# A change to a kernel

A Trainium2 kernel in raw Bass. Each change is traced through the code before it is run; then its result is given, and at the end why.

## The inputs

From the reference program:

~~~python
kernel_name = 'mk_perceiver_d1_seqx_r2_9c17eb'
~~~

The reference program's inputs, by name, type and shape:

~~~text
x: float32 [4, 128, 512]
ctx_1024: float32 [4, 2048, 512]
fside_1x1xSxS2_0: float32 [1, 1, 128, 2048]
L0_xattn_Wq: float32 [512, 512]
L0_xattn_Wk: float32 [512, 512]
L0_xattn_Wv: float32 [512, 512]
L0_xattn_Wo: float32 [512, 512]
L0_attn_lower_bound: float32 [512]
L0_attn_attn_norm_w: float32 [512]
L0_attn_w_i: float32 [512, 512]
L0_attn_w_f: float32 [512, 512]
L0_attn_w_g: float32 [512, 512]
L0_attn_g_norm_w: float32 [512]
L0_attn_w_o: float32 [512, 512]
L0_attn_mlp_norm_w: float32 [512]
L0_attn_w_gate: float32 [2816, 512]
L0_attn_w_down: float32 [512, 1408]
L0_ffn_Wr: float32 [512, 8]
L0_ffn_br: float32 [8]
L0_ffn_W1: float32 [8, 512, 2048]
L0_ffn_b1: float32 [8, 2048]
L0_ffn_W2: float32 [8, 2048, 512]
L0_ffn_b2: float32 [8, 512]
~~~

## The kernel

This version passes the check below. Parts that the changes do not touch are left out, as marked.

~~~python
from contextlib import ExitStack
import concourse.bass as bass
from concourse import mybir
F32 = mybir.dt.float32
F32R = mybir.dt.float32r
BF16 = mybir.dt.bfloat16
I32 = mybir.dt.int32
U32 = mybir.dt.uint32
ALU = mybir.AluOpType
ACT = mybir.ActivationFunctionType
AX = mybir.AxisListType
P = 128
B = 4
D = 512
DT = D // P
KEYS = 2048
HEADS = 16
DH = D // HEADS
QUAD = P // DH
QUADS = B * DT
# ... lines 21 to 25 left out
CHUNKS = KEYS // CHUNK
BANK = 512
EXPERTS = 8
HID = 2048
HT = HID // P
STACKS = 4
WIDTHS = (192, 176, 160, 128, 128, 128, 128, 128)
SLOTS = max(WIDTHS)
# ... lines 34 to 36 left out
COLS = {"i": DT * D, "f": DT * D, "g": DT * D, "o": DT * D, "gate": DT * 2 * INNER, "down": IT * D}
FIRST = {mat: sum(COLS[m] for m in MATS[:i]) for i, mat in enumerate(MATS)}
# ... lines 39 to 51 left out
    def __init__(self, sem, keys, by=1):
        self.sem, self.by, self.turn = sem, by, 0
        self.keys = [key if isinstance(key, tuple) else (key,) for key in keys]
        self.value = {key: (i + 1) * by for i, key in enumerate(self.keys)}
    def at(self, *key):
        return self.sem, self.value[key]
    def made(self, *key):
        assert self.keys[self.turn] == key, (self.keys[self.turn], key)
        self.turn += 1
        return self.sem, self.by
class Steps:
    def __init__(self, sem):
        self.sem, self.count = sem, 0
    def made(self):
        self.count += 1
        return self.sem, 1
    def last(self):
        return self.sem, self.count
class Ring:
    def __init__(self, banks, first=0):
        self.banks, self.turn, self.of = banks, first, {}
        self.freed = {w: None for w in banks}
    def take(self, use, freed):
        w = self.banks[self.turn % len(self.banks)]
        self.turn += 1
        return w, self.hold(w, use, freed)
    def restart(self):
        self.turn = 0
    def hold(self, w, use, freed):
        before, self.freed[w], self.of[use] = self.freed[w], freed, w
        return before
# ... lines 83 to 86 left out
        self.first = {mat: min(p for p, (m, _) in enumerate(self.pieces) if m == mat) for mat in mats}
# ... lines 88 to 96 left out
def perceiver_block(nc, a, out):
    with ExitStack() as life:
        def sb(name, shape, dt, stack=life):
            return stack.enter_context(nc.sbuf_tensor(name, shape, dt))
        def sem(name):
            return life.enter_context(nc.semaphore(name))
        def events(name, keys, by=1):
            return Events(sem(name), list(keys), by)
        psum = life.enter_context(nc.psum_tensor("psum", [P, 8, BANK], F32))
        ident = sb("ident", [P, P], F32)
# ... lines 107 to 109 left out
        x1 = sb("x1", [P, B, D], F32)
# ... lines 111 to 161 left out
        rows = lambda w: w.rearrange("(k p) n -> p k n", p=P)
# ... lines 163 to 183 left out
        def quarter(j, at=0):
            first = (j + at) % QUAD * DH
# ... lines 186 to 271 left out
        def projected_tiles(b):
            order = [("keys", c, m) for c in range(CHUNKS) for m in range(DT if c < CHUNKS - 1 else DT - 1)]
# ... lines 274 to 284 left out
        def tensor_attention(pe):
            def project_key_tile(b, c, m, ks=range(DT)):
                number, half = CHUNKS * b + c, c % 2
                if ks[0] == 0:
                    w, free = work.take(("keys", b, c, m), keys_copied.at(b, c, m))
# ... lines 290 to 301 left out
            def project_value_tile(b, kt, ks=range(DT)):
                half, t = kt // VTILES % 2, kt % VTILES
                if ks[0] == 0:
                    w, free = work.take(("values", b, kt), values_copied(b, kt))
# ... lines 306 to 317 left out
            def join_sums(b):
                window = WINDOWS[b]
                columns = len(window.sums)
                w, free = work.take(("mean", b), mean_ready.at(b))
# ... lines 322 to 325 left out
            def project_queries():
                for t in range(B):
                    w, free = work.take(("x", t), x_copied.at(t))
# ... lines 329 to 335 left out
                for g in range(DT):
                    w, free = work.take(("q", g), q_scaled.at(g))
# ... lines 338 to 345 left out
            def score(n, j, c):
# ... lines 347 to 350 left out
                w, free = scores.take((n, j, c), biased.at(n, j, c))
# ... lines 352 to 389 left out
            def turn_sums(n):
                w, free = (scores.take(("sums", n), sums_copied.at(n)) if n < QUADS - 1 else
# ... lines 392 to 462 left out
        def vector_attention(dve):
# ... lines 464 to 558 left out
            def ternary_step(b, tile):
                window = WINDOWS[b]
                if window.sum_at <= tile < window.sum_at + len(window.sums):
                    column = tile - window.sum_at
                    mat, part = window.sums[column]
                    width = COLS[mat] // window.parts
                    lo = (window.first[mat] + 1) * window.size + part * width
# ... lines 566 to 780 left out
        def sync_attention(sp):
# ... lines 782 to 801 left out
            def load_stack(n, j):
                place = stack_place(n, j)
# ... lines 804 to 814 left out
            def ternary_step(b, tile):
                window = WINDOWS[b]
                if tile == window.load_at:
                    sp.wait_ge(*turned.at(DT * b - 1, LAST))
                    for mat in window.mats:
                        source = rows(a[f"w_{mat}_t"])
                        lo = (window.first[mat] + 1) * window.size
# ... lines 822 to 824 left out
                for half, store_at in window.stores:
                    if tile == store_at:
                        count, size = len(window.pieces) // 2, window.size
                        first = half * count
                        lo = FIRST[window.mats[0]] + first * size
# ... lines 830 to 882 left out
        GATE_AT, STACKED = (16, 8, 0), 24
# ... lines 884 to 906 left out
        b1_all = sb("b1_all", [P, EXPERTS, HT], F32, region_2)
        b2_raw = sb("b2_raw", [STACKED, D], F32, region_2)
        b2_stack = sb("b2_stack", [STACKED, D], F32R, region_2)
        gate_stack = sb("gate_stack", [P, B, STACKED], F32R, region_2)
        iota_e = sb("iota_e", [P, EXPERTS], F32, region_2)
        later_e = sb("later_e", [P, EXPERTS], F32, region_2)
        allowed = sb("allowed", [P, EXPERTS], F32, region_2)
        iota_s = sb("iota_s", [P, SLOTS], F32, region_2)
        token = sb("token", [P, B * EXPERTS], F32, region_2)
        token_halves = sb("token_halves", [P, 2, B], F32, region_2)
        token_parts = sb("token_parts", [P, B, 2], BF16, region_2)
        before = sb("before", [P, P], BF16, region_2)
# ... lines 919 to 926 left out
        GROUPS = ((0, BANK), (BANK, BANK), (2 * BANK, INNER - 2 * BANK))
        SHARED = 1
        z_tiles = tuple(range(k0, min(k0 + QUAD, IT)) for k0 in range(0, IT, QUAD))
        Z_BY_VECTOR = 1
        ROW = D + 4
# ... lines 932 to 938 left out
        xm = sb("xm", [P, B, ROW], F32)
# ... lines 940 to 943 left out
        tokens = range(B)
# ... lines 945 to 994 left out
        last = QUADS - 1
# ... lines 996 to 1005 left out
        def tensor_recurrence(pe, turn_pair, multiply_pair, turn_sums, add_attention, add_attention_early):
            def take(use, *freed):
                w, free = eight.take(use, freed)
                if free is None:
                    ring = scores if w in scores.banks else work
                    free = (ring.freed[w] if w in ring.banks else weighted.at(last),)
                for one in free:
                    pe.wait_ge(*one)
                return w
# ... lines 1015 to 1054 left out
            def multiply_up(b, i):
                lo, count = GROUPS[i]
# ... lines 1057 to 1203 left out
        def vector_recurrence(dve, move_pair, spread_sums, copy_sums, finish, add_attention):
# ... lines 1205 to 1268 left out
            def swish_up(b, i):
                lo, count = GROUPS[i]
                part = z[:, b, lo:lo + count]
                dve.wait_ge(*up_sigmoid.at(b, i))
                dve.scalar_tensor_tensor(part, psum[:, eight.of["gate", b, i], 0:count], tok[:, 2, b:b + 1], part,
                                         ALU.mult, ALU.mult).then_inc(*up_swished.made(b, i))
            def gate_up(b, i):
                lo, count = GROUPS[i]
# ... lines 1277 to 1425 left out
        def scalar_recurrence(act, raise_head, move_pair):
# ... lines 1427 to 1467 left out
            def sigmoid_up(b, i):
                lo, count = GROUPS[i]
# ... lines 1470 to 1490 left out
            def copy_x2(b):
                act.wait_ge(*x2_turned.at(b))
                act.copy(xmT[:, :, tokens_of(b)],
                         psum[:, eight.of["x", b], :].rearrange("p (k t) -> p k t", k=DT)).then_inc(
# ... lines 1495 to 1604 left out
        def gpsimd_recurrence(pool):
            own = gpsimd_own
            def root(key, b, eps, width=D):
# ... lines 1608 to 1610 left out
                pool.tensor_scalar(dst, dst, 1.0 / width, eps, ALU.mult, ALU.add).then_inc(*own.made())
# ... lines 1612 to 1626 left out
            def least_centred(b):
                pool.wait_ge(*row_measured.at(1, b))
                pool.tensor_scalar(scalars("centred")[:, b:b + 1], meanvar[:, b, 1:2], 1e-6 * (1.0 + 1e-6),
                                   1e-6 * 1e-6 * 1e-5, ALU.mult, ALU.add).then_inc(*own.made())
            def least(key, b):
                dst = scalars(key)[:, b:b + 1]
                pool.wait_ge(*squared.at(key, b))
                pool.tensor_scalar(dst, dst, 1e-6 / D, 1e-6 * 1e-6, ALU.mult, ALU.add).then_inc(*own.made())
            def spread_rows(layer, b, rstd):
                pool.wait_ge(*row_measured.at(layer, b))
                pool.tensor_scalar(rstd, meanvar[:, b, 1:2], 1.0, 1e-5, ALU.mult, ALU.add).then_inc(*own.made())
# ... lines 1638 to 1655 left out
            def spread_quantum(b):
                pool.wait_ge(*quantum_ready.at("a", b))
                pool.tensor_copy(spread[:, b, :], scalars("a_quantum")[:, b:b + 1].broadcast_to([P, P])).then_inc(
# ... lines 1659 to 1678 left out
            def join_residual(b):
                pool.wait_ge(*o_added.at(b))
                pool.tensor_tensor(x1[:, b, :], x1[:, b, :], resid[:, b, :], ALU.add).then_inc(*x1_joined.made(b))
            def gate_up(b):
                lo, count = GROUPS[SHARED]
# ... lines 1684 to 1687 left out
            def split_b2():
                pool.wait_ge(*route_in.at("b2", GATE_AT[-1]))
                pool.tensor_copy(b2_stack[:, :], b2_raw[:, :]).then_inc(*own.made())
# ... lines 1691 to 1793 left out
        def sync_recurrence(sp, store_quad):
            lo, hi = FIRST["gate"], FIRST["down"]
            sp.wait_ge(*keys_projected.at(B - 1, CHUNKS - 1, DT - 1))
            sp.wait_ge(*ternary_stored.at(B - 1, 1))
            sp.dma_start(ternary[:, 0:lo], ternary_dram[:, 0:lo]).then_inc(*ternary_in.made("recurrence"))
            sp.wait_ge(*scored.at(last, QUAD - 1, UNITS - 1))
            sp.wait_ge(*attended_stored.at(QUADS - DT - 1))
            sp.dma_start(wo_sb[:, :, :], rows(a["wo"])).then_inc(*attended_in.made("wo"))
# ... lines 1802 to 1804 left out
            for n, key in enumerate(("attn_norm", "g_norm", "mlp_norm")):
                sp.dma_start(gains[:, n, :], a[key].rearrange("(o d) -> o d", o=1).broadcast_to([P, D])).then_inc(
# ... lines 1807 to 1809 left out
            sp.dma_start(ternary[:, lo:hi], ternary_dram[:, lo:hi]).then_inc(*wq_in.made("gate"))
# ... lines 1811 to 1818 left out
            sp.dma_start(br[:, :], a["br"].rearrange("(o e) -> o e", o=1).broadcast_to([P, EXPERTS])).then_inc(
                *route_in.made("br"))
            sp.dma_start(b1_all[:, :, :], a["b1_t"]).then_inc(*route_in.made("b1"))
            for at in GATE_AT:
                sp.dma_start(b2_raw[at:at + EXPERTS, :], a["b2"]).then_inc(*route_in.made("b2", at))
            for b in tokens:
                sp.wait_ge(*row_normed.at(2, b))
                sp.dma_start(xm_dram[b * P:(b + 1) * P, 0:D], xm[:, b, 0:D]).then_inc(*rows_out.made(b))
        h_high = sb("h_high", [P, HT, P], F32R)
        xg = sb("xg", [P, 2, 2, ROW], F32)
        xT = sb("xT", [P, 2, DT, SLOTS], F32)
# ... lines 1830 to 1835 left out
        b1 = sb("b1", [P, EXPERTS, HT], F32)
        b1_at = sb("b1_at", [P, EXPERTS, HT, EXPERTS], F32)
        apart = sb("apart", [P, B, 2], F32)
        onehot = sb("onehot", [P, 2 * B, EXPERTS], F32)
        gate = sb("gate", [P, B, EXPERTS], F32)
        gate_second = sb("gate_second", [P, B, EXPERTS], F32)
        gateT = sb("gateT", [STACKED, B * P], F32R)
        chosen = sb("chosen", [P, B, EXPERTS], BF16)
        keys_e = sb("keys_e", [P, EXPERTS], F32)
        ranked = sb("ranked", [P, EXPERTS], F32)
        order = sb("order", [P, EXPERTS], U32)
        order_f = sb("order_f", [P, EXPERTS], F32)
        over = sb("over", [P, EXPERTS], F32)
        load = sb("load", [P, 1], I32)
        same = sb("same", [P, EXPERTS, EXPERTS], F32)
        place = sb("place", [P, B, EXPERTS], F32)
        place_in = sb("place_in", [P, B, EXPERTS], F32)
# ... lines 1853 to 1858 stand in the diff
        out_rows = out.rearrange("b s d -> (b s) d")
        JOBS = [(r, 0, width) for r, width in enumerate(WIDTHS)]
        MAIN = len(JOBS)
        for r, width in enumerate(WIDTHS):
            JOBS += [(r, lo, min(P, B * P - lo)) for lo in range(width, B * P, P)]
        def tiles_of(q):
            width = JOBS[q][2]
# ... lines 1866 to 1873 stand in the diff
        each = range(len(JOBS))
        with_tiles = [(q, st) for q in each for st, _ in tiles_of(q)]
        wides = [q for q in each if wide(q)]
        pieces = [(q, i) for q in each for i in range(PIECES)]
        weights_in = [events(f"piece{i}_in", pieces[i::PLACES], 16) for i in range(PLACES)]
        narrows = [q for q in each if not wide(q)]
        HALVES_OF = [(j, s) for j in range(DT) for s in range(2)]
        high_made, low_made = (events(name, [(q, *half) for q in narrows for half in HALVES_OF])
                               for name in ("high_made", "low_made"))
        h_high_made, h_low_made = (events(name, [(q, g) for q in narrows for g in range(DT)])
                                   for name in ("h_high_made", "h_low_made"))
# ... lines 1885 to 1893 stand in the diff
        hidden_a = events("hidden_a", [(q, h) for q in each for h in range(1, HT, 2)])
        w2_used = events("w2_used", [(q, j) for q in each for j in range(DT - 1)])
        y_done = events("y_done", [(q, k) for q in each for k in range(DT if wide(q) else 1)])
        yT_v = events("yT_v", [(q, k) for q in wides for k in range(0, DT, 2)])
        yT_a = events("yT_a", [(q, k) for q in wides for k in range(1, DT, 2)])
        y_turned = events("y_turned", [(q, st) for q in wides for st, _ in tiles_of(q)])
# ... lines 1900 to 1908 stand in the diff
            return weights_in[place_of(q, i)].at(q, i)
        def rows_of(s):
            return slice(2 * s, 2 * s + 2)
        def last_tile(q):
            return tiles_of(q)[-1][0]
        def hidden_ready(q, h):
            return (hidden_a if h % 2 else hidden_v).at(q, h)
        def y_place(q, k):
            return psum[:, y_banks.of[q, k], 0:JOBS[q][2]]
        def tensor_experts(pe):
            pe.wait_ge(*routed_v.at("chosen"))
# ... lines 1920 to 1931 left out
            mm.then_inc(*routed_t.made("places"))
            def find_rows(q):
                w, free = spare_banks.take(("ids", q), ids_ready.at(q))
                pe.wait_ge(*picks.at(q))
                if free:
                    pe.wait_ge(*free)
                for st, count in tiles_of(q):
                    for b in tokens:
                        mm = pe.matmul(psum[0:count, w, 2 * st:2 * st + 2], pick[:, b, st * P:st * P + count],
                                       token_parts[:, b, :], start=(b == 0), stop=(b == B - 1))
                mm.then_inc(*ids_done.made(q))
            def turn_rows(q):
                for st, count in tiles_of(q):
                    w, free = spare_banks.take(("rows", q, st), rows_ready_v.at(q) if st else rows_ready_a.at(q))
                    if st == 0:
                        pe.wait_ge(*gathered.at(q, last_tile(q)))
                    if free:
                        pe.wait_ge(*free)
                    for k in range(DT):
                        mm = pe.transpose(psum[:, w, k * P:k * P + count], xg[0:count, q % 2, st, k * P:(k + 1) * P],
                                          ident[0:count, 0:count])
                    mm.then_inc(*rows_turned.made(q, st))
            def hidden_tile(q, h):
                width, piece = JOBS[q][2], place_of(q, h // 4)
# ... lines 1956 to 1962 stand in the diff
                if free:
                    pe.wait_ge(*free)
                for k in range(DT):
                    mm = pe.matmul(psum[:, w, 0:width], wring[piece][:, k, h % 4 * P:(h % 4 + 1) * P],
                                   xT[:, q % 2, k, 0:width], start=(k == 0), stop=(k == DT - 1))
                mm.then_inc(*hidden_done.made(q, h))
            def output_wide(q):
                width = JOBS[q][2]
                for k in range(DT):
                    _, free = y_banks.take((q, k), (yT_a if k % 2 else yT_v).at(q, k))
                    pe.wait_ge(*free)
# ... lines 1974 to 1984 left out
            def output_narrow(q):
                width = JOBS[q][2]
                w, free = y_banks.take((q, 0), y_ready_a.at(q))
                pe.wait_ge(*free)
                for h in range(HT):
# ... lines 1990 to 1997 left out
                    mm = pe.matmul(psum[0:width, w, :], h_low[:, h, 0:width], high, start=False, stop=(h == HT - 1))
                    if h % 4 == 3 and h < HT - 1:
                        mm.then_inc(*w2_used.made(q, h // 4))
                mm.then_inc(*y_done.made(q, 0))
            def turn_output(q):
                pe.wait_ge(*yT_v.at(q, DT - 2))
                pe.wait_ge(*yT_a.at(q, DT - 1))
                for st, count in tiles_of(q):
                    w, free = spare_banks.take(("y", q, st), y_ready_v.at(q) if st else y_ready_a.at(q))
                    pe.wait_ge(*free)
                    for k in range(DT):
# ... lines 2009 to 2014 stand in the diff
                    turn_rows(first)
                for q in range(first, end):
# ... lines 2017 to 2024 stand in the diff
                    if wide(q):
# ... lines 2026 to 2044 stand in the diff
                with pe.If_cmp(fullest, 0, "IS_GT"):
                    jobs(MAIN, len(JOBS))
        def vector_experts(dve):
            own = vector_own
            dve.wait_ge(*constants.at("router"))
            dve.wait_ge(*own.last())
            dve.tensor_tensor(apart[:, :, 0], best[:, :, 1], best[:, :, 0],
                              ALU.subtract).then_inc(*routed_v.made("apart"))
            dve.tensor_copy(xm[:, :, D:D + 2], best_at[:, :, 0:2]).then_inc(*own.made())
            dve.wait_ge(*own.last())
            for i in range(2):
                marked = dve.tensor_tensor(
                    onehot[:, i * B:(i + 1) * B, :],
                    iota_e[:, :].rearrange("p (o e) -> p o e", o=1).broadcast_to([P, B, EXPERTS]),
                    xm[:, :, D + i:D + i + 1].broadcast_to([P, B, EXPERTS]), ALU.is_equal)
            marked.then_inc(*own.made())
            dve.wait_ge(*own.last())
            dve.tensor_tensor(chosen[:, :, :], onehot[:, 0:B, :], onehot[:, B:2 * B, :],
                              ALU.add).then_inc(*routed_v.made("chosen"))
            dve.wait_ge(*routed_a.at("second"))
            dve.tensor_scalar(apart[:, :, 0], apart[:, :, 1], 1.0, None, ALU.add).then_inc(*own.made())
            dve.wait_ge(*own.last())
            dve.reciprocal(xm[:, :, D + 2], apart[:, :, 0]).then_inc(*own.made())
            dve.wait_ge(*own.last())
# ... lines 2069 to 2107 stand in the diff
                    marked = dve.tensor_scalar(pick[:, b, 0:width], iota_s[:, 0:width], float(lo),
                                               place_r[:, b, r:r + 1], ALU.add, ALU.is_equal)
                marked.then_inc(*picks.made(q))
            def copy_ids(q):
                w = spare_banks.of["ids", q]
                if q >= IDS:
                    dve.wait_ge(*scattered.at(q - IDS, last_tile(q - IDS)))
                dve.wait_ge(*ids_done.at(q))
                for st, count in tiles_of(q):
                    summed = dve.tensor_scalar(row_id[0:count, q % IDS, st:st + 1], psum[0:count, w, 2 * st:2 * st + 1],
# ... lines 2118 to 2124 stand in the diff
                                    psum[:, spare_banks.of["rows", q, st], :].rearrange("p (k t) -> p k t", k=DT)
                                    [:, :, 0:count]).then_inc(*rows_ready_v.made(q))
            def gate_slots(q):
                r = JOBS[q][0]
                dve.wait_ge(*gathered.at(q, last_tile(q)))
                for st, count in tiles_of(q):
                    for i in range(2):
                        part = dve.scalar_tensor_tensor(
                            slot_gate[0:count, q % 2, st, i:i + 1], xg[0:count, q % 2, st, D + i:D + i + 1],
                            order_f[0:count, r:r + 1], xg[0:count, q % 2, st, D + 2 + i:D + 3 + i], ALU.is_equal,
                            ALU.mult)
                part.then_inc(*own.made())
                dve.wait_ge(*own.last())
                for st, count in tiles_of(q):
                    joined = dve.tensor_tensor(slot_gate[0:count, q % 2, st, 2:3], slot_gate[0:count, q % 2, st, 0:1],
                                               slot_gate[0:count, q % 2, st, 1:2], ALU.add)
                joined.then_inc(*gates_ready.made(q))
            def hidden_tile(q, h):
                r, _, width = JOBS[q]
                dve.wait_ge(*hidden_done.at(q, h))
                dve.tensor_scalar(hidden[:, h, 0:width], psum[:, hidden_banks.of["hidden", q, h], 0:width],
                                  b1[:, r, h:h + 1], 0.0, ALU.add, ALU.max).then_inc(*hidden_v.made(q, h))
            def low_weights(q, j, s):
                dve.wait_ge(*high_made.at(q, j, s))
                at = place_of(q, DT + j)
                dve.tensor_tensor(w_low[at][:, rows_of(s), :], wring[at][:, rows_of(s), :],
                                  w_high[j][:, rows_of(s), :].bitcast(F32),
                                  ALU.subtract).then_inc(*low_made.made(q, j, s))
            def low_hidden(q, g):
                width = JOBS[q][2]
                dve.wait_ge(*h_high_made.at(q, g))
                dve.tensor_tensor(h_low[:, 4 * g:4 * g + 4, 0:width], hidden[:, 4 * g:4 * g + 4, 0:width],
                                  h_high[:, 4 * g:4 * g + 4, 0:width].bitcast(F32),
                                  ALU.subtract).then_inc(*h_low_made.made(q, g))
            def copy_yT(q, k):
                dve.wait_ge(*y_done.at(q, k))
                dve.tensor_copy(yT[:, k, 0:JOBS[q][2]], y_place(q, k)).then_inc(*yT_v.made(q, k))
            def gate_output(q):
                st, count = tiles_of(q)[1]
                if q >= 2:
                    dve.wait_ge(*scattered.at(q - 2, last_tile(q - 2)))
                dve.wait_ge(*gates_ready.at(q))
                dve.wait_ge(*y_turned.at(q, st))
                dve.tensor_scalar(y_rows[0:count, q % 2, st, :], psum[0:count, spare_banks.of["y", q, st], :],
# ... lines 2169 to 2185 stand in the diff
                            low_weights(q, *half)
# ... lines 2187 to 2195 stand in the diff
                            if h >= 4 and h % 4 == 0:
                                low_hidden(q, h // 4 - 1)
                    if not wide(q):
                        low_hidden(q, DT - 1)
                    if q + 1 < end:
                        copy_rows(q + 1)
                        gate_slots(q + 1)
                    ahead = list(HALVES_OF[:4]) if q + 1 < end and not wide(q + 1) else []
                    for k in range(0, DT, 2):
                        for half in ahead[k:k + 2]:
                            low_weights(q + 1, *half)
                        if wide(q):
                            copy_yT(q, k)
            mark_picks(0)
            for i, part in enumerate((gate, gate_second)):
# ... lines 2211 to 2217 stand in the diff
            parts = [gate_stack[:, :, at:at + EXPERTS] for at in GATE_AT]
            dve.tensor_copy(parts[0], gate[:, :, :]).then_inc(*own.made())
            dve.tensor_copy(parts[2], gate[:, :, :])
            dve.wait_ge(*own.last())
            dve.tensor_tensor(parts[1], gate[:, :, :], parts[0].bitcast(F32),
                              ALU.subtract).then_inc(*routed_v.made("gate"))
# ... lines 2224 to 2240 stand in the diff
            with dve.register("fullest") as fullest:
                dve.reg_load(fullest, load[0:1, 0:1])
                with dve.If_cmp(fullest, 0, "IS_GT"):
                    mark_picks(MAIN)
                    copy_ids(MAIN)
                    jobs(MAIN, len(JOBS))
        def scalar_experts(act):
# ... lines 2248 to 2255 stand in the diff
                act.copy(xT[:, q % 2, :, 0:count],
                         psum[:, spare_banks.of["rows", q, 0], :].rearrange("p (k t) -> p k t", k=DT)
                         [:, :, 0:count]).then_inc(*rows_ready_a.made(q))
            def hidden_tile(q, h):
                r, _, width = JOBS[q]
                act.wait_ge(*hidden_done.at(q, h))
                act.activation(hidden[:, h, 0:width], psum[:, hidden_banks.of["hidden", q, h], 0:width], ACT.Relu,
                               bias=b1[:, r, h:h + 1]).then_inc(*hidden_a.made(q, h))
            def high_weights(q, j, s):
# ... lines 2265 to 2269 left out
                act.copy(w_high[j][:, rows_of(s), :], wring[at][:, rows_of(s), :]).then_inc(*high_made.made(q, j, s))
            def high_hidden(q, g):
                width = JOBS[q][2]
                act.wait_ge(*hidden_v.at(q, 4 * g + 2))
                act.wait_ge(*hidden_a.at(q, 4 * g + 3))
                act.copy(h_high[:, 4 * g:4 * g + 4, 0:width],
                         hidden[:, 4 * g:4 * g + 4, 0:width]).then_inc(*h_high_made.made(q, g))
            def copy_yT(q, k):
                act.wait_ge(*y_done.at(q, k))
                act.copy(yT[:, k, 0:JOBS[q][2]], y_place(q, k)).then_inc(*yT_a.made(q, k))
            def gate_output(q):
                count = tiles_of(q)[0][1]
                if q >= 2:
                    act.wait_ge(*scattered.at(q - 2, last_tile(q - 2)))
                act.wait_ge(*gates_ready.at(q))
                if wide(q):
                    act.wait_ge(*y_turned.at(q, 0))
                    w = spare_banks.of["y", q, 0]
                else:
                    act.wait_ge(*y_done.at(q, 0))
                    w = y_banks.of[q, 0]
                act.activation(y_rows[0:count, q % 2, 0, :], psum[0:count, w, :], ACT.Copy,
# ... lines 2292 to 2298 stand in the diff
                                high_weights(q, *half)
# ... lines 2300 to 2305 stand in the diff
                                high_hidden(q, h // 4)
                            if h + 1 in LATER_HALVES:
                                high_weights(q, *LATER_HALVES[h + 1])
                    if q + 1 < end:
                        copy_rows(q + 1)
                    ahead = list(HALVES_OF[:4]) if q + 1 < end and not wide(q + 1) else []
                    for k in range(1, DT, 2):
                        for half in ahead[k - 1:k + 1]:
                            high_weights(q + 1, *half)
                        if wide(q):
# ... lines 2316 to 2321 stand in the diff
            with act.register("fullest") as fullest:
                act.reg_load(fullest, load[0:1, 0:1])
                with act.If_cmp(fullest, 0, "IS_GT"):
                    jobs(MAIN, len(JOBS))
        def gpsimd_experts(pool):
# ... lines 2327 to 2333 stand in the diff
                    pool.indirect_dma_start(
                        xg[0:count, q % 2, st, :], None, xm_dram,
                        bass.IndirectOffsetOnAxis(ap=row_id[0:count, q % IDS, st:st + 1], axis=0),
                        bounds_check=B * P - 1).then_inc(*gathered.made(q, st))
            def scatter(q):
                if q == 0:
                    pool.wait_ge(*out_begun.at(B - 1))
                else:
                    pool.wait_ge(*scattered.at(q - 1, last_tile(q - 1)))
# ... lines 2343 to 2345 left out
                for st, count in tiles_of(q):
                    pool.indirect_dma_start(
                        out_rows, bass.IndirectOffsetOnAxis(ap=row_id[0:count, q % IDS, st:st + 1], axis=0),
                        y_rows[0:count, q % 2, st, :], None, bounds_check=B * P - 1,
                        compute_op=ALU.add).then_inc(*scattered.made(q, st))
            def jobs(first, end):
# ... lines 2352 to 2358 left out
                pool.wait_ge(*scattered.at(end - 1, last_tile(end - 1)))
            pool.wait_ge(*rows_out.at("meta"))
            jobs(0, MAIN)
            pool.wait_ge(*routed_v.at("load"))
# ... lines 2363 to 2366 left out
        def sync_experts(sp):
            sp.wait_ge(*routed_v.at("meta"))
            sp.dma_start(xm_dram[:, D:ROW].rearrange("(b p) i -> p b i", p=P), xm[:, :, D:ROW]).then_inc(
                *rows_out.made("meta"))
            sp.wait_ge(*routed_v.at("order"))
            def expert_at(r):
                return sp.value_load(order[0:1, r:r + 1], min_val=0, max_val=EXPERTS - 1)
            def load_piece(q, i, at):
                at_place = place_of(q, i)
                if PIECES * q + i >= PLACES:
# ... lines 2377 to 2381 left out
                    else:
                        sp.wait_ge(*y_done.at(used, DT - 1 if wide(used) else 0))
                if i < DT:
                    source = a["w1"][bass.ds(at, 1), :, i * D:(i + 1) * D].rearrange("e (k p) n -> p (e k) n", p=P)
                else:
                    lo = (i - DT) * DT * P
                    source = a["w2"][bass.ds(at, 1), lo:lo + DT * P, :].rearrange("e (h p) n -> p (e h) n", p=P)
                sp.dma_start(wring[at_place][:, :, :], source).then_inc(*weights_in[at_place].made(q, i))
            def load_job(q):
# ... lines 2391 to 2398 stand in the diff
                sp.dma_start(out[b], x1[:, b, :]).then_inc(*out_begun.made(b))
            for q in range(1, MAIN):
                load_job(q)
            sp.wait_ge(*routed_v.at("load"))
            with sp.register("fullest") as fullest:
                sp.reg_load(fullest, load[0:1, 0:1])
                with sp.If_cmp(fullest, 0, "IS_GT"):
                    for q in range(MAIN, len(JOBS)):
# ... lines 2407 to 2410 left out
        def _(engine):
# ... lines 2412 to 2415 left out
        def _(engine):
# ... lines 2417 to 2420 left out
        def _(engine):
# ... lines 2422 to 2425 left out
        def _(engine):
# ... lines 2427 to 2430 left out
        def _(engine):
# ... lines 2432 to 2459 left out
~~~

## The check

Each version is built for the chip and then run in the instruction-level simulator with its race detector on. The run must end, and the outputs must be finite and agree with the reference within bounds. A version can fail by a data race, a semaphore race, a deadlock, NaN or inf, wrong values, a read of memory that it has not written, or a refusal by the build. The simulator fills memory that was never written with NaN and refuses most reads of bytes that still belong to an earlier tile.

## Change 1, to the kernel above

~~~diff
--- before.py
+++ after.py
@@ -1853,6 +1853,7 @@
         place_at = sb("place_at", [P, B, EXPERTS, EXPERTS], F32)
         place_r = sb("place_r", [P, B, EXPERTS], F32)
         pick = sb("pick", [P, B, SLOTS], BF16)
+        first_pick = sb("first_pick", [P, B, SLOTS], F32)
         IDS = 4
         row_id = sb("row_id", [P, IDS, 2], U32)
         slot_gate = sb("slot_gate", [P, 2, 2, 3], F32)
@@ -1866,8 +1867,8 @@
             return [(st, min(P, width - st * P)) for st in range(-(-width // P))]
         def wide(q):
             return JOBS[q][2] > P
-        routed_v = events("routed_v", ["apart", "chosen", "meta", "order", "gate", "load", ("out", 0), ("out", 1), "b1",
-                                       ("out", 2), ("out", 3)])
+        routed_v = events("routed_v", ["apart", "chosen", "meta", "order", "first", "b1", "gate", "load",
+                                       *(("out", b) for b in tokens)])
         routed_t = events("routed_t", ["places", "gatesT", *(("b2", b) for b in tokens)])
         routed_a = events("routed_a", ["table", "second", "gatesT"])
         out_begun = events("out_begun", tokens, 16)
@@ -1885,9 +1886,9 @@
         picks = events("picks", each)
         ids_done, ids_ready = events("ids_done", each), events("ids_ready", each)
         gathered = events("gathered", with_tiles, 16)
-        rows_turned = events("rows_turned", with_tiles)
+        rows_turned = events("rows_turned", [*((0, k) for k in range(DT)), *(key for key in with_tiles if key[0])])
         rows_ready_a = events("rows_ready_a", each)
-        rows_ready_v = events("rows_ready_v", wides)
+        rows_ready_v = events("rows_ready_v", [q for q in wides if q])
         gates_ready = events("gates_ready", each)
         hidden_done = events("hidden_done", [(q, h) for q in each for h in range(HT)])
         hidden_v = events("hidden_v", [(q, h) for q in each for h in range(0, HT, 2)])
@@ -1900,9 +1901,11 @@
         y_ready_a, y_ready_v = events("y_ready_a", each), events("y_ready_v", wides)
         scattered = events("scattered", with_tiles, 16)
         hidden_banks, spare_banks, y_banks = Ring((0, 1, 2)), Ring((3, 6, 7)), Ring((4, 5))
-        TURN_AT, ID_AT, BEFORE_ROWS = 2, 5, 2
+        TURN_AT, ID_AT = 2, 5
+        FIRST_IDS, GATES_AT, B2_AT, SECOND_IDS, FIRST_GATES = 2, 3, (4, 5), 7, 10
         LATER_HALVES = {4: (2, 0), 6: (2, 1), 8: (3, 0), 10: (3, 1)}
-        b2_banks = ((hidden_banks, 0), (hidden_banks, 1), (y_banks, 4), (y_banks, 5))
+        b2_banks = (y_banks, y_banks, spare_banks, spare_banks)
+        first_banks = (y_banks, y_banks, spare_banks, spare_banks)
         def place_of(q, i):
             return (PIECES * q + i) % PLACES
         def arrived(q, i):
@@ -1956,7 +1959,7 @@
                 w, free = hidden_banks.take(("hidden", q, h), hidden_ready(q, h))
                 if h == 0:
                     pe.wait_ge(*rows_ready_a.at(q))
-                    if wide(q):
+                    if wide(q) and q:
                         pe.wait_ge(*rows_ready_v.at(q))
                 if h % 4 == 0:
                     pe.wait_ge(*arrived(q, h // 4))
@@ -2009,6 +2012,32 @@
                         mm = pe.transpose(psum[0:count, w, k * P:(k + 1) * P], yT[:, k, st * P:st * P + count],
                                           ident[:, :])
                     mm.then_inc(*y_turned.made(q, st))
+            def pick_rows():
+                width = JOBS[0][2]
+                pe.wait_ge(*routed_v.at("first"))
+                for k, ring in enumerate(first_banks):
+                    w, _ = ring.take(("first", k), rows_ready_a.at(0))
+                    for b in tokens:
+                        mm = pe.matmul(psum[:, w, 0:width], xm[:, b, k * P:(k + 1) * P], first_pick[:, b, 0:width],
+                                       start=(b == 0), stop=(b == B - 1))
+                    mm.then_inc(*rows_turned.made(0, k))
+            def turn_gates():
+                w, free = spare_banks.take("gatesT", routed_a.at("gatesT"))
+                pe.wait_ge(*routed_v.at("gate"))
+                pe.wait_ge(*free)
+                for b in tokens:
+                    mm = pe.transpose(psum[0:STACKED, w, b * P:(b + 1) * P], gate_stack[:, b, :].bitcast(F32),
+                                      ident[:, :])
+                mm.then_inc(*routed_t.made("gatesT"))
+            def product_b2(b):
+                w, free = b2_banks[b].take(("b2", b), routed_v.at("out", b))
+                if b == 0:
+                    pe.wait_ge(*routed_a.at("gatesT"))
+                pe.wait_ge(*free)
+                for lo, end in ((0, P), (P, P + SLOTS), (P + SLOTS, D)):
+                    mm = pe.matmul(psum[:, w, lo:end], gateT[:, b * P:(b + 1) * P], b2_stack[:, lo:end], start=True,
+                                   stop=True)
+                mm.then_inc(*routed_t.made("b2", b))
             def jobs(first, end):
                 if first:
                     find_rows(first)
@@ -2017,8 +2046,16 @@
                     for h in range(HT):
                         if h == TURN_AT and q > first and wide(q - 1):
                             turn_output(q - 1)
-                        if h == ID_AT and q + 1 < end:
+                        if h == (ID_AT if q else SECOND_IDS) and q + 1 < end:
                             find_rows(q + 1)
+                        if q == 0:
+                            if h == FIRST_IDS:
+                                find_rows(0)
+                            if h == GATES_AT:
+                                turn_gates()
+                            if h in B2_AT:
+                                for b in (0, 1) if h == B2_AT[0] else (2, 3):
+                                    product_b2(b)
                         hidden_tile(q, h)
                     if q + 1 < end:
                         turn_rows(q + 1)
@@ -2026,19 +2063,7 @@
                         output_wide(q)
                     else:
                         output_narrow(q)
-            find_rows(0)
-            pe.wait_ge(*routed_v.at("gate"))
-            for b in tokens:
-                mm = pe.transpose(psum[0:STACKED, 2, b * P:(b + 1) * P], gate_stack[:, b, :].bitcast(F32), ident[:, :])
-            mm.then_inc(*routed_t.made("gatesT"))
-            hidden_banks.hold(2, "gatesT", routed_a.at("gatesT"))
-            for b, (ring, w) in enumerate(b2_banks):
-                ring.hold(w, ("b2", b), routed_v.at("out", b))
-                if b == 0:
-                    pe.wait_ge(*routed_a.at("gatesT"))
-                pe.matmul(psum[:, w, :], gateT[:, b * P:(b + 1) * P], b2_stack[:, :], start=True,
-                          stop=True).then_inc(*routed_t.made("b2", b))
-            turn_rows(0)
+            pick_rows()
             jobs(0, MAIN)
             with pe.register("fullest") as fullest:
                 pe.reg_load(fullest, load[0:1, 0:1])
@@ -2069,39 +2094,55 @@
             dve.tensor_tensor(xm[:, :, D + 3], apart[:, :, 1], xm[:, :, D + 2],
                               ALU.mult).then_inc(*routed_v.made("meta"))
             counts = psum[:, 1, 2 * B * EXPERTS:(2 * B + 1) * EXPERTS]
+            flat_place, flat_in = (rows[:, :, :].rearrange("p b e -> p (b e)") for rows in (place, place_in))
+            def place_by_rank(lo, end):
+                n = end - lo
+                dve.tensor_tensor(place_at[:, :, lo:end, :],
+                                  same[:, lo:end, :].rearrange("p (o r) e -> p o r e", o=1).broadcast_to(
+                                      [P, B, n, EXPERTS]),
+                                  place[:, :, :].rearrange("p b (o e) -> p b o e", o=1).broadcast_to(
+                                      [P, B, n, EXPERTS]), ALU.mult).then_inc(*own.made())
+                dve.wait_ge(*own.last())
+                dve.tensor_reduce(place_r[:, :, lo:end], place_at[:, :, lo:end, :], AX.X,
+                                  ALU.add).then_inc(*own.made())
+                dve.wait_ge(*own.last())
             dve.wait_ge(*routed_t.at("places"))
             dve.scalar_tensor_tensor(keys_e[:, :], counts, float(EXPERTS), later_e[:, :], ALU.mult,
                                      ALU.add).then_inc(*own.made())
-            dve.wait_ge(*own.last())
+            dve.tensor_tensor(flat_place, psum[:, 1, B * EXPERTS:2 * B * EXPERTS], token[:, :],
+                              ALU.add).then_inc(*own.made())
+            dve.wait_ge(own.sem, own.count - 1)
             dve.max(ranked[:, :], keys_e[:, :]).then_inc(*own.made())
-            dve.wait_ge(*own.last())
+            dve.wait_ge(own.sem, own.count - 1)
+            dve.tensor_tensor(flat_in, psum[:, 1, 0:B * EXPERTS], flat_place, ALU.subtract).then_inc(*own.made())
+            dve.wait_ge(own.sem, own.count - 1)
+            dve.tensor_tensor(same[:, :, :],
+                              keys_e[:, :].rearrange("p (o e) -> p o e", o=1).broadcast_to([P, EXPERTS, EXPERTS]),
+                              ranked[:, :].rearrange("p (r o) -> p r o", o=1).broadcast_to([P, EXPERTS, EXPERTS]),
+                              ALU.is_equal).then_inc(*own.made())
+            dve.wait_ge(own.sem, own.count - 1)
+            dve.tensor_tensor(place_in[:, :, :], place_in[:, :, :], chosen[:, :, :], ALU.mult).then_inc(*own.made())
             dve.max_index(order[:, :], ranked[:, :], keys_e[:, :]).then_inc(*routed_v.made("order"))
-            dve.tensor_tensor(place[:, :, :].rearrange("p b e -> p (b e)"),
-                              psum[:, 1, B * EXPERTS:2 * B * EXPERTS],
-                              token[:, :], ALU.add).then_inc(*own.made())
-            dve.wait_ge(*own.last())
-            dve.tensor_tensor(place_in[:, :, :].rearrange("p b e -> p (b e)"), psum[:, 1, 0:B * EXPERTS],
-                              place[:, :, :].rearrange("p b e -> p (b e)"), ALU.subtract).then_inc(*own.made())
-            dve.tensor_copy(order_f[:, :], order[:, :])
-            dve.wait_ge(*own.last())
-            dve.tensor_tensor(place_in[:, :, :], place_in[:, :, :], chosen[:, :, :], ALU.mult).then_inc(*own.made())
             dve.wait_ge(*own.last())
             dve.tensor_tensor(place[:, :, :], place[:, :, :], place_in[:, :, :], ALU.add).then_inc(*own.made())
-            dve.tensor_tensor(same[:, :, :],
-                              order_f[:, :].rearrange("p (r o) -> p r o", o=1).broadcast_to([P, EXPERTS, EXPERTS]),
-                              iota_e[:, :].rearrange("p (o e) -> p o e", o=1).broadcast_to([P, EXPERTS, EXPERTS]),
-                              ALU.is_equal).then_inc(*own.made())
             dve.wait_ge(*own.last())
-            dve.tensor_tensor(place_at[:, :, :, :],
-                              same[:, :, :].rearrange("p (o r) e -> p o r e", o=1).broadcast_to(
-                                  [P, B, EXPERTS, EXPERTS]),
-                              place[:, :, :].rearrange("p b (o e) -> p b o e", o=1).broadcast_to(
-                                  [P, B, EXPERTS, EXPERTS]), ALU.mult).then_inc(*own.made())
+            place_by_rank(0, 1)
+            for b in tokens:
+                marked = dve.tensor_scalar(first_pick[:, b, 0:JOBS[0][2]], iota_s[:, 0:JOBS[0][2]],
+                                           place_r[:, b, 0:1], None, ALU.is_equal)
+            marked.then_inc(*routed_v.made("first"))
+            dve.tensor_tensor(b1_at[:, :, :, :],
+                              b1_all[:, :, :].rearrange("p (o e) h -> p o h e", o=1).broadcast_to(
+                                  [P, EXPERTS, HT, EXPERTS]),
+                              same[:, :, :].rearrange("p r (o e) -> p r o e", o=1).broadcast_to(
+                                  [P, EXPERTS, HT, EXPERTS]), ALU.mult).then_inc(*own.made())
             dve.wait_ge(*own.last())
-            dve.tensor_reduce(place_r[:, :, :].rearrange("p b r -> p (b r)"),
-                              place_at[:, :, :, :].rearrange("p b r e -> p (b r) e"), AX.X,
-                              ALU.add).then_inc(*own.made())
-            dve.wait_ge(*own.last())
+            dve.tensor_reduce(b1[:, :, :].rearrange("p r h -> p (r h)"),
+                              b1_at[:, :, :, :].rearrange("p r h e -> p (r h) e"), AX.X,
+                              ALU.add).then_inc(*routed_v.made("b1"))
+            dve.wait_ge(*routed_v.at("order"))
+            dve.tensor_copy(order_f[:, :], order[:, :])
+            place_by_rank(1, EXPERTS)
             def mark_picks(q):
                 r, lo, width = JOBS[q]
                 for b in tokens:
@@ -2118,7 +2159,7 @@
                                                psum[0:count, w, 2 * st + 1:2 * st + 2], None, ALU.add)
                 summed.then_inc(*ids_ready.made(q))
             def copy_rows(q):
-                if wide(q):
+                if wide(q) and q:
                     st, count = tiles_of(q)[1]
                     dve.wait_ge(*rows_turned.at(q, st))
                     dve.tensor_copy(xT[:, q % 2, :, P:P + count],
@@ -2169,17 +2210,14 @@
                                   slot_gate[0:count, q % 2, st, 2:3], None, ALU.mult).then_inc(*y_ready_v.made(q))
             def add_b2(b):
                 dve.wait_ge(*routed_t.at("b2", b))
-                dve.tensor_tensor(x1[:, b, :], psum[:, b2_banks[b][0].of["b2", b], :], x1[:, b, :],
+                dve.tensor_tensor(x1[:, b, :], psum[:, b2_banks[b].of["b2", b], :], x1[:, b, :],
                                   ALU.add).then_inc(*routed_v.made("out", b))
             def jobs(first, end):
                 for q in range(first, end):
-                    if q == first:
+                    if q == first and q:
                         copy_rows(q)
                         gate_slots(q)
-                    if q == 0:
-                        add_b2(2)
-                        add_b2(3)
-                    if q + 1 < end:
+                    if q + 1 < end and q:
                         mark_picks(q + 1)
                     if q == first and not wide(q):
                         for half in HALVES_OF[:4]:
@@ -2187,9 +2225,17 @@
                     for h in range(0, HT, 2):
                         if h == TURN_AT and q > first and wide(q - 1):
                             gate_output(q - 1)
-                        if h == ID_AT + 1 and q + 1 < end:
+                        if h == (ID_AT if q else SECOND_IDS) + 1 and q + 1 < end:
                             copy_ids(q + 1)
+                        if (q, h) == (0, FIRST_GATES):
+                            gate_slots(0)
                         hidden_tile(q, h)
+                        if (q, h) == (0, FIRST_IDS):
+                            copy_ids(0)
+                            mark_picks(1)
+                        if q == 0 and h in (B2_AT[0], B2_AT[0] + 2):
+                            for b in (0, 1) if h == B2_AT[0] else (2, 3):
+                                add_b2(b)
                         if not wide(q):
                             if h in LATER_HALVES:
                                 low_weights(q, *LATER_HALVES[h])
@@ -2211,7 +2257,6 @@
                 halves = dve.tensor_tensor(part[:, :, :], onehot[:, i * B:(i + 1) * B, :],
                                            xm[:, :, D + 2 + i:D + 3 + i].broadcast_to([P, B, EXPERTS]), ALU.mult)
             halves.then_inc(*own.made())
-            copy_ids(0)
             dve.wait_ge(*own.last())
             dve.tensor_tensor(gate[:, :, :], gate[:, :, :], gate_second[:, :, :], ALU.add).then_inc(*own.made())
             dve.wait_ge(*own.last())
@@ -2224,17 +2269,6 @@
             dve.tensor_tensor(over[:, :], ranked[:, :], allowed[:, :], ALU.is_gt).then_inc(*own.made())
             dve.wait_ge(*own.last())
             dve.tensor_reduce(load[:, :], over[:, :], AX.X, ALU.max).then_inc(*routed_v.made("load"))
-            add_b2(0)
-            add_b2(1)
-            dve.tensor_tensor(b1_at[:, :, :, :],
-                              b1_all[:, :, :].rearrange("p (o e) h -> p o h e", o=1).broadcast_to(
-                                  [P, EXPERTS, HT, EXPERTS]),
-                              same[:, :, :].rearrange("p r (o e) -> p r o e", o=1).broadcast_to(
-                                  [P, EXPERTS, HT, EXPERTS]), ALU.mult).then_inc(*own.made())
-            dve.wait_ge(*own.last())
-            dve.tensor_reduce(b1[:, :, :].rearrange("p r h -> p (r h)"),
-                              b1_at[:, :, :, :].rearrange("p r h e -> p (r h) e"), AX.X,
-                              ALU.add).then_inc(*routed_v.made("b1"))
             dve.wait_ge(*routed_v.at("b1"))
             jobs(0, MAIN)
             dve.wait_ge(*routed_v.at("load"))
@@ -2248,8 +2282,16 @@
             act.activation(slot_gate[0:1, 0, 0, 0:1], ident[0:1, 0:1], ACT.Exp).then_inc(*routed_a.made("table"))
             act.wait_ge(*routed_v.at("apart"))
             act.activation(apart[:, :, 1], apart[:, :, 0], ACT.Exp).then_inc(*routed_a.made("second"))
-            act.wait_ge(*routed_t.at("gatesT"))
-            act.copy(gateT[:, :], psum[0:STACKED, 2, :]).then_inc(*routed_a.made("gatesT"))
+            def copy_gates():
+                act.wait_ge(*routed_t.at("gatesT"))
+                act.copy(gateT[:, :], psum[0:STACKED, spare_banks.of["gatesT"], :]).then_inc(
+                    *routed_a.made("gatesT"))
+            def copy_picked():
+                width = JOBS[0][2]
+                for k, ring in enumerate(first_banks):
+                    act.wait_ge(*rows_turned.at(0, k))
+                    copied = act.copy(xT[:, 0, k, 0:width], psum[:, ring.of["first", k], 0:width])
+                copied.then_inc(*rows_ready_a.made(0))
             def copy_rows(q):
                 count = tiles_of(q)[0][1]
                 act.wait_ge(*rows_turned.at(q, 0))
@@ -2292,7 +2334,7 @@
                                scale=slot_gate[0:count, q % 2, 0, 2:3]).then_inc(*y_ready_a.made(q))
             def jobs(first, end):
                 for q in range(first, end):
-                    if q == first:
+                    if q == first and q:
                         copy_rows(q)
                         if not wide(q):
                             for half in HALVES_OF[:4]:
@@ -2300,6 +2342,8 @@
                     for h in range(1, HT, 2):
                         if h == TURN_AT + 1 and q > first and wide(q - 1):
                             gate_output(q - 1)
+                        if (q, h) == (0, GATES_AT):
+                            copy_gates()
                         hidden_tile(q, h)
                         if not wide(q):
                             if h % 4 == 3:
@@ -2316,6 +2360,7 @@
                             copy_yT(q, k)
                     if not wide(q):
                         gate_output(q)
+            copy_picked()
             act.wait_ge(*routed_v.at("b1"))
             jobs(0, MAIN)
             act.wait_ge(*routed_v.at("load"))
@@ -2327,7 +2372,8 @@
             own = gpsimd_own
             def gather(q):
                 if q >= 2:
-                    pool.wait_ge(*rows_turned.at(q - 2, last_tile(q - 2)))
+                    if q > 2:
+                        pool.wait_ge(*rows_turned.at(q - 2, last_tile(q - 2)))
                     pool.wait_ge(*gates_ready.at(q - 2))
                 pool.wait_ge(*ids_ready.at(q))
                 for st, count in tiles_of(q):
@@ -2391,8 +2437,6 @@
                 at = expert_at(JOBS[q][0])
                 for i in range(PIECES):
                     load_piece(q, i, at)
-                    if (q, i) == (0, BEFORE_ROWS - 1):
-                        sp.wait_ge(*gathered.at(0, last_tile(0)))
             load_job(0)
             for b in tokens:
                 sp.wait_ge(*routed_v.at("out", b))
~~~

### Trace

1. The diff, hunk by hunk.
- New `first_pick` [P, 4, 192] F32, 3072 bytes per partition.
- `routed_v` is reordered: apart 1, chosen 2, meta 3, order 4, first 5, b1 6, gate 7, load 8, out 9 to 12.
- `rows_turned` gets (0,0)..(0,3) in place of job 0's tiles. `rows_ready_v` loses job 0.
- New schedule constants. `b2_banks` and `first_banks` are both y, y, spare, spare.
- PE: `hidden_tile` skips `rows_ready_v` for q = 0. New `pick_rows` is placed ahead of the jobs, `turn_gates` and `product_b2` inside job 0; the prologue goes.
- Vector: the routing chain is reordered with `own.count - 1` waits, `same` comes from keys, `place_by_rank` is split, b1 is early. Job 0's `copy_ids`, `mark_picks(1)`, `gate_slots(0)` and `add_b2` move into the h loop.
- Scalar: `copy_gates`, `copy_picked`. Pool: `gather(2)` drops its `rows_turned` wait. Sync: a `gathered` wait is dropped.

2. Space. `first_pick` adds 3 KiB per partition. Many allocations are left out, so no total can be formed; the place exists only as a residual risk.

3. Event order, since `made` asserts it. Vector makes apart, chosen, meta, then `max_index` makes order, the first_pick loop makes first, the b1 reduce makes b1, then gate, load, and `add_b2` 0, 1 after h=4 and 2, 3 after h=6. That is the declared list. `rows_turned`: `pick_rows` makes (0,0..3), then `turn_rows(1)` onward. `rows_ready_v`: `copy_rows` returns early for q = 0, so 1 and 2 come first. `picks`: 0, then 1 after `copy_ids(0)`, then 2 at the head of job 1. `gates_ready`: 0 at h=10, 1 at the job's tail. No assertion fires.

4. The routing chain with counts from c. keys_e makes c+1, flat_place c+2. Wait c+1, then `max` reads keys_e and makes c+3. Wait c+2, then flat_in reads flat_place, c+4. Wait c+3, then `same` reads keys_e and ranked, c+5. Wait c+4, then place_in *= chosen, c+6; `max_index` reads keys_e and ranked, both waited for. Wait c+6, then place += place_in, c+7, and wait. Is a wait one short of the count ambiguous? Only Vector adds to this semaphore, and the Trainium skill calls VectorE's queue strict FIFO, so value c+n marks the first n results. Each read has its producer's wait; closed.

5. Is the new `same` the same matrix? Old: order_f[r] == e. New: keys_e[e] == ranked[r]. keys_e is counts*8 + `later_e`; ties would set two columns. `later_e` is filled in lines left out, but its name and the factor `float(EXPERTS)` fit a distinct tie-break in 0..7, which makes keys integers, unique and exact in fp32. Ranked is the descending top 8 of 8, and `max_index` names the same positions. Equal values result.

6. `place_by_rank(0, 1)` writes place_at[:, :, 0:1, :] from same[:, 0:1, :] broadcast to [P,4,1,8], reduces X to place_r[:, :, 0:1], with waits. `place_by_rank(1, 8)` touches ranks 1 to 7 only, so no overlap. first_pick compares iota_s with place_r[:, b, 0:1]; `mark_picks(0)` adds lo = 0 first, so both picks agree. The order_f copy follows a wait on order and precedes later own increments that are waited for; its reader, `gate_slots`, is later still.

7. b1_at now runs before gate. Who has waited for the b1_all DMA? In the old path the Vector waits before it were routed_t, routed_a, ids_done, the router constant and its own. The PE work behind the later of these waited only on vector and scalar results in printed lines. The only places for the DMA wait are therefore before "places", and Vector still waits `routed_t.at("places")` first. Closed as far as printed lines go.

8. `pick_rows` operands: lhsT is xm[:, b, 128 columns] F32, rhs is first_pick[:, b, 0:192] F32, output 192 fp32 columns in one bank, accumulated over b. It yields x^T for the slots, feature on partition: exactly the layout xT[:, 0, k, 0:192]. Vector's xm writes in `vector_experts` are in columns D and above, disjoint. The wait that orders the xm rows for PE is in lines left out; Sync's wait on row_normed(2, b) shows the rows predate the stores, and router results depend on this stage. Could empty slots differ? place gives chosen tokens `psum[:, 1, 0:B * EXPERTS]` and others psum + token, so the old one-hot and the new are built from the same places and select the same rows.

9. Banks for the first takes: 4, 5, 3, 6, with `w, _` ignoring the freed value. Could a recurrence reader still be in them? PE waits "first"; Vector reached it after `routed_a.at("second")`, so earlier Scalar reads are done, and earlier Vector reads precede in its queue. Bank 1, holding counts, was last read by flat_in, before "first"; hidden tile 1 uses it afterwards.

10. Ring by hand. Spare (3,6,7): first 3, 6; ids0 7; gatesT 3, waits rows_ready_a(0); b2[2] 6, waits rows_ready_a(0); b2[3] 7, waits ids_ready(0); ids1 3, waits routed_a gatesT; rows1 6 and 7, wait out 2 and out 3; y(0,0) 3, waits ids_ready(1). y ring: first 4, 5; b2[0], b2[1] 4, 5 wait rows_ready_a(0); output k=0, 1 wait out 0 and out 1; k=2 waits yT_v(0,0). Every reuse waits on its reader. Scalar and Vector look up banks by key, so `of` holds the right ones.

11. `product_b2` writes columns 0..128, 128..320, 320..512, each start=True. The Trainium skill says the flag clears bits over the bank, not data, and nothing accumulates afterwards, so all 512 columns stand. The increment is on the last, and matmuls finish in program order.

12. Deadlock in job 0? PE tile 0 needs rows_ready_a(0) from `copy_picked`, which needs only `pick_rows`. Before tile 2: picks(0), made before Vector's jobs. Before tile 3: gate, also made. Tile 3 needs hidden_v(0,0). Before tile 4: routed_a gatesT, which Scalar makes at h=3 before its own tile 3, after tile 1. Before tile 5: bank 7 needs ids_ready(0), made after Vector's tile 2. Vector's add_b2(0) after tile 4 and add_b2(2) after tile 6 follow their products. Before tile 7: picks(1), made after tile 2. Vector at h=8 waits ids_done(1), issued before tile 7. At h=10 it waits gathered(0), needing ids_ready(0) and the meta store. No cycle.

13. Sync: load_job(0) needs "order" and, if the ring is short, job 0 progress; then it waits out 0..3, made by h=6 with job 0 weights alone. Pool's scatter(0) waits out_begun(3), later. No cycle here.

14. Write-after-read. `mark_picks(1)` overwrites pick after `copy_ids(0)` waited ids_done(0). `gather(2)` reuses xg slot 0: PE no longer reads it for q = 0, and Vector's read ends at gates_ready(0), still waited. xT slot 0 is rewritten for q = 2 after rows_turned(2), behind job 0's tiles on PE. slot_gate's Scalar table write precedes "second". PE reads `load` for its branch after waiting out 0 (9), above load (8).

15. Weighing: no fault found. The riskiest new access is `pick_rows` into banks 3 to 6 with the freed value ignored; `pe.wait_ge(*routed_v.at("first"))`, behind Vector's wait on "second", closes it. Remaining risk is the uncounted 3 KiB and the left-out wait for xm. The forecast is a pass.

Verdict before the run: it passes the check (chance of passing: 80 in 100).

### Result

The version failed with a semaphore race.

~~~text
SemaphoreRace: DVE (I-12466) waits for semaphore $239 gathered >= 32, which can be met by Pool (I-17035) (incremented it to 16), Pool (I-17038) (incremented it to 32) and also by Pool (I-17042) (incremented it to 48), Pool (I-17045) (incremented it to 64): on hardware the wait may pass after either.
~~~

## Trying a fix

DVE's `gathered >= 32` is `gate_slots(0)`: job 0 has two tiles, at 16 each. Pool's I-17035 and I-17038 are `gather(0)`; I-17042 and I-17045 are `gather(1)`. `gather(1)` waits only on `ids_ready.at(1)`. The change makes it in `copy_ids(1)` at h = `SECOND_IDS + 1` = 8, but puts `gate_slots(0)` at `FIRST_GATES` = 10. So 48 and 64 are ordered after neither DVE's wait nor the increments to 32. Before the change `gate_slots(0)` preceded `copy_ids(1)`. A repair can restore an order. A Pool wait on `gathered.at(0, last_tile(0))` would do, but Vector's program order needs no added wait. `FIRST_GATES` = 8 alone fails, since `copy_ids` comes first within h = 8, so the blocks swap too. Later jobs keep `gate_slots(q)` before `copy_ids(q + 1)`.

~~~diff
--- before.py
+++ after.py
@@ -1903,5 +1903,5 @@
         hidden_banks, spare_banks, y_banks = Ring((0, 1, 2)), Ring((3, 6, 7)), Ring((4, 5))
         TURN_AT, ID_AT = 2, 5
-        FIRST_IDS, GATES_AT, B2_AT, SECOND_IDS, FIRST_GATES = 2, 3, (4, 5), 7, 10
+        FIRST_IDS, GATES_AT, B2_AT, SECOND_IDS, FIRST_GATES = 2, 3, (4, 5), 7, 8
         LATER_HALVES = {4: (2, 0), 6: (2, 1), 8: (3, 0), 10: (3, 1)}
         b2_banks = (y_banks, y_banks, spare_banks, spare_banks)
@@ -2226,8 +2226,8 @@
                         if h == TURN_AT and q > first and wide(q - 1):
                             gate_output(q - 1)
+                        if (q, h) == (0, FIRST_GATES):
+                            gate_slots(0)
                         if h == (ID_AT if q else SECOND_IDS) + 1 and q + 1 < end:
                             copy_ids(q + 1)
-                        if (q, h) == (0, FIRST_GATES):
-                            gate_slots(0)
                         hidden_tile(q, h)
                         if (q, h) == (0, FIRST_IDS):
~~~

At h = 8 DVE waits for `gathered` 32 before it can make `ids_ready` 2, so `gather(1)` is ordered after that wait. `gather(0)` needs `ids_ready` 1, made after tile 2, and the meta store; neither needs DVE's h = 8, so no cycle arises. Event orders, counts and space stay the same. What remains is a second fault that the first hid, in the rest of job 0 or in left-out lines; that risk looks modest. Chance of passing: 86 in 100.

The patched version passed the check.

The run confirms that `gate_slots(0)` ahead of `copy_ids(1)` removes the race and that no other fault showed; the patched version was not run on a chip. The patch cures the fault by Vector's program order, with no added wait. It gives up the chance of issuing `gather(1)` before Vector has seen job 0's gathers land. The left-out lines of Pool's `jobs` were not needed for this. No other printed place needs mending.

## Why change 1 failed

The deciding rule is that an increment which a wait did not count is safe if ordered after that wait, or after the increments that the wait counted. Before the change both held through Vector's `gate_slots(0)` and PE's `turn_rows(0)`, which waited for job 0's gathers ahead of `find_rows(1)`.

The Trainium skill's DMA page says why it matters: each engine adds its own part of the 16, so two DMAs in flight on one semaphore can meet a wait before the first has landed. A chip could therefore read stale gate columns of `xg`; not run there.

The trace in hindsight. Step 12 holds as far as it goes, but left off too early. It set down "Vector at h=8 waits ids_done(1)" and "At h=10 it waits gathered(0), needing ids_ready(0) and the meta store", and tested these only for a cycle, not for who else could raise `gathered`. Step 14 followed `gather(2)`, but no step followed `gather(1)`, for which `gather` prints only `pool.wait_ge(*ids_ready.at(q))`, since `q >= 2` guards the others.

Laying h=8 beside h=10 on Vector, with the counts 16, 32, 48, 64 on `gathered`, would have shown that no printed line keeps `gather(1)` behind either side. Pool's `jobs` is left out, so only the message rules out a wait there.

Step 1 listed the dropped `gathered` wait on Sync and the departed PE prologue, whose `turn_rows(0)` carried another. No later step asked which wait for job 0's gathers still preceded job 1's. Step 15's "no fault found" was thus false; the space and `xm` doubts it named were not the cause, and the patched version passed with both unchanged.

To carry over. When a change delays a wait on a DMA semaphore shared by successive jobs, or removes such waits, check that some wait for the earlier job's full count still comes before the next job's DMA can be issued, whichever engine makes that wait.
